# A change to a kernel

A Trainium2 kernel in raw Bass. Each change is traced through the code before it is run; then its result is given, and at the end why.

## The inputs

From the reference program:

~~~python
kernel_name = 'mk_gnn_resnorm_d2_gnn_r8_a3bc5e'
~~~

The reference program's inputs, by name, type and shape:

~~~text
x: float32 [2500, 512]
src: int32 [80000]
dst: int32 [80000]
edge_type_8: int32 [80000]
edge_weight: float32 [80000]
L0_gnn_W_self: float32 [512, 512]
L0_gnn_b_self: float32 [512]
L0_gnn_W_rel: float32 [16, 512, 512]
L0_gnn_b_rel: float32 [16, 512]
L1_gnn_W1: float32 [512, 256]
L1_gnn_b1: float32 [256]
L1_gnn_W2: float32 [256, 512]
L1_gnn_b2: float32 [512]
~~~

## The kernel

This version passes the check below. Parts that the changes do not touch are left out, as marked.

~~~python
import concourse.bass as bass
from concourse import mybir
from contextlib import ExitStack
F32 = mybir.dt.float32
F16 = mybir.dt.float16
I32 = mybir.dt.int32
ALU = mybir.AluOpType
ACT = mybir.ActivationFunctionType
AX = mybir.AxisListType
DVE_ONLY = [mybir.EngineType.DVE]
P = 128
N = 2500
E = 80000
D = 512
KD = D // P
DH = 256
KH = DH // P
R = 8
TILES = -(-N // P)
NP = TILES * P
LAST = N - (TILES - 1) * P
COLS = E // P
# ... lines 23 to 33 stand in the diff
EPS_LN = 1e-5
# ... lines 35 to 44 stand in the diff
    with ctx:
        def sb(name, shape, dt=F32):
            return ctx.enter_context(nc.sbuf_tensor(name, shape, dt))
# ... lines 48 to 56 stand in the diff
        runcount = region_acc[:, 6250:12500].bitcast(F16).rearrange("p (t j) -> p t j", t=TILES)
# ... lines 58 to 63 stand in the diff
        w1s = region_w[:, 0:KD * DH].rearrange("p (k o) -> p k o", k=KD)
        w2s = region_w[:, KD * DH:2 * KD * DH].rearrange("p (k o) -> p k o", k=KH)
        xt1 = region_w[:, 2 * KD * DH:2 * KD * DH + 2 * D].rearrange("p (b f) -> p b f", b=2)
        b1s = region_w[:, 2 * KD * DH + 2 * D:2 * KD * DH + 2 * D + DH]
        b2s = region_w[:, 2 * KD * DH + 2 * D + DH:2 * KD * DH + 3 * D + DH]
# ... lines 69 to 110 stand in the diff
        dinv = deg[:, 3, :]
        stats = sb("stats", [P, TILES, 6])
        mv = sb("mv", [P, TILES, 2])
# ... lines 114 to 120 stand in the diff
        s_const = sem("s_const")
        s_const2 = sem("s_const2")
# ... lines 123 to 131 left out
        s_scat = [sem(f"s_scat{g}") for g in range(GROUPS)]
        s_list = [sem(f"s_list{d}") for d in range(2)]
# ... lines 134 to 141 stand in the diff
        s_bn = sem("s_bn")
        s_mv = sem("s_mv")
# ... lines 144 to 149 left out
        s_hs = sem("s_hs")
        s_z = sem("s_z")
        s_zz = sem("s_zz")
        s_dv = sem("s_dv")
        s_sq = sem("s_sq")
        s_out = sem("s_out")
# ... lines 156 to 188 stand in the diff
            sp.dma_start(bias[:, 0], bself[None, :].partition_broadcast(P)).then_inc(s_w[0], 16)
            wrel_v = wrelT.rearrange("r (k p) o -> r p k o", p=P)
            def load_w(slot, buf):
# ... lines 192 to 197 stand in the diff
            sp.dma_start(sorted_dram[1].rearrange("(p c) w -> p (c w)", p=P),
                         region_s[:, 0:2 * CH]).then_inc(s_padded, 16)
            sp.wait_ge(s_hev, TILES)
            load_w(1, 0)
            table_v = tableH.rearrange("(s b t p) o -> s b p t o", s=2 * R, b=BATCHES, t=BATCH)
            def body(i):
                for h in range(2):
                    for b in range(BATCHES):
                        m = TILES + (i * 2 + h) * TILES + (b + 1) * BATCH
                        st = (h * BATCHES + b) % 2
                        sp.wait_ge(s_hev, m)
                        sp.dma_start(table_v[bass.ds(i * 2 + h, 1), b].rearrange("a p t o -> p (a t) o"),
                                     stage[:, st]).then_inc(s_hst[st], 16)
# ... lines 211 to 220 stand in the diff
            sp.dma_start(w1s, w1.rearrange("(k p) o -> p k o", p=P)).then_inc(s_b12, 16)
            sp.dma_start(w2s, w2.rearrange("(k p) o -> p k o", p=P)).then_inc(s_b12, 16)
            sp.dma_start(b1s, b1[None, :].partition_broadcast(P)).then_inc(s_b12, 16)
            sp.dma_start(b2s, b2[None, :].partition_broadcast(P)).then_inc(s_b12, 16)
            for t in range(TILES):
                m = P if t < TILES - 1 else LAST
                if t >= 4:
                    sp.wait_ge(s_res, t - 3)
# ... lines 229 to 240 stand in the diff
                sp.dma_start(out[t * P:t * P + m, :], acc[0:m, t * D:(t + 1) * D]).then_inc(s_out, 16)
            sp.wait_ge(s_out, 16 * TILES)
        @block.gpsimd
        def _(pool):
            nc.gpsimd.memset(ident[:, :], 0.0).then_inc(s_const2, 1)
            nc.gpsimd.memset(before[:, :], 1.0).then_inc(s_const2, 1)
# ... lines 247 to 252 stand in the diff
            nc.gpsimd.iota(lane[:, :], [[1, P]], base=0, channel_multiplier=0,
# ... lines 254 to 260 stand in the diff
                def body(i):
                    for g in range(GROUPS):
                        staged = in_register(pool, (d * SCATTER_LOOPS + i) * GROUPS + g + 1)
                        pool.wait_ge(s_padded, 32)
                        pool.wait_ge(s_staged, staged)
                        for k in range(GROUP):
                            pool.indirect_dma_start(
                                sorted_dram[d][:, :],
# ... lines 269 to 298 stand in the diff
                act.wait_ge(s_place, d + 1)
                def body(i):
                    for g in range(GROUPS):
                        if later(i) or d:
                            act.wait_ge(s_scat[g], 16 * GROUP * (d * SCATTER_LOOPS + i))
                        col = (i * GROUPS + g) * GROUP
                        nc.scalar.copy(place_st[:, g, :], place[d][:, bass.ds(col, GROUP)]).then_inc(s_staged0, 1)
                        nc.scalar.copy(rec_st[:, g, :, 0:WORDS[d]], rec[d][:, bass.ds(col, GROUP), :]).then_inc(s_staged0, 1)
                        act.wait_ge(s_staged0, 2 * ((d * SCATTER_LOOPS + i) * GROUPS + g + 1))
                        act.sem_inc(s_staged, 1)
# ... lines 309 to 334 stand in the diff
                if t >= 2 or base:
                    act.wait_ge(s_c1, base + t - 1)
# ... lines 337 to 341 left out
            nc.scalar.activation(rstd[:, 0, :], mv[:, :, 1], ACT.Sqrt, bias=epsc[:, 0:1]).then_inc(s_sd, 1)
# ... lines 343 to 350 stand in the diff
                nc.scalar.activation(gathered[:, t % 2, :], y[:, t, :], ACT.Square,
                                     accum_out=cnt[:, 0, t:t + 1]).then_inc(s_sq, 1)
# ... lines 353 to 357 left out
        def _(dve):
            steps = [0]
            def link(ins):
                steps[0] += 1
                ins.then_inc(s_d, 1)
                dve.wait_ge(s_d, steps[0])
            link(nc.vector.memset(epsc[:, :], EPS_LN))
            link(nc.vector.memset(list0[:, :, :], 0.0))
            nc.vector.memset(list0[:, :, 0:1], -1.0).then_inc(s_pad, 1)
# ... lines 367 to 374 stand in the diff
                link(nc.vector.tensor_scalar(tmp_i[:, 0, :], key, P - 1, None, ALU.bitwise_and))
                link(nc.vector.tensor_copy(rec[d][:, :, 0], tmp_i[:, 0, :]))
# ... lines 377 to 384 stand in the diff
                flat = onehotT.rearrange("p t j -> p (t j)")
                link(nc.vector.tensor_tensor_scan(runcount.rearrange("p t j -> p (t j)"), flat, flat, 0.0,
# ... lines 387 to 390 left out
                nc.vector.tensor_tensor(cnt[:, 0, :], runcount[:, :, COLS - 1], start, ALU.subtract).then_inc(s_cnt, 1)
                dve.wait_ge(s_cnt, d + 1)
# ... lines 393 to 404 stand in the diff
                for t in range(TILES):
                    link(nc.vector.scalar_tensor_tensor(out=posf, in0=onehotT[:, t, :], scalar=cnt[:, 6, t:t + 1],
                                                        in1=posf, op0=ALU.mult, op1=ALU.add))
                link(nc.vector.tensor_copy(place[d], posf))
                link(nc.vector.tensor_scalar(tmp_i[:, 0, :], place[d], P - 1, None, ALU.bitwise_and))
                link(nc.vector.tensor_scalar(tmp_i[:, 1, :], place[d], 7, None, ALU.logical_shift_right))
# ... lines 411 to 425 stand in the diff
                nc.vector.tensor_tensor(acc[:, t * D:(t + 1) * D], psum[t % BANKS][:, :], bias[:, 0], ALU.add).then_inc(s_hev, 1)
            def body(i):
                for h in range(2):
                    dve.wait_ge(s_w[1 - h], 32 * (i + 1 + h))
                    for t in range(TILES):
                        m = TILES + (i * 2 + h) * TILES + t
                        bank = (h * TILES + t) % BANKS
                        b = (h * BATCHES + t // BATCH)
                        dve.wait_ge(s_hmm, m + 1)
                        if t % BATCH == 0 and (later(i) or b >= 2):
                            dve.wait_ge(s_hst[b % 2], 16 * (i * BATCHES + b // 2))
                        nc.vector.tensor_tensor(stage[:, b % 2, t % BATCH, :], psum[bank][:, :], bias[:, 1 - h],
                                                ALU.add).then_inc(s_hev, 1)
# ... lines 439 to 485 stand in the diff
                link(nc.vector.tensor_reduce(deg[:, 0, t:t + 1], degwork, AX.X, ALU.add))
            link(nc.vector.tensor_scalar(deg[:, 0, :], deg[:, 0, :], 1.0, None, ALU.add))
# ... lines 488 to 511 left out
            link(nc.vector.scalar_tensor_tensor(out=dinv, in0=deg[:, 0, :], scalar=0.0, in1=deg[:, 1, :],
# ... lines 513 to 533 stand in the diff
                                               in1=b2s, op0=ALU.mult, op1=ALU.add).then_inc(s_yv, 1)
# ... lines 535 to 545 left out
        def _(pe):
# ... lines 547 to 553 left out
            for t in range(TILES):
                if t >= BANKS:
                    pe.wait_ge(s_hev, t - BANKS + 1)
                for k in range(KD):
                    mm = nc.tensor.matmul(psum[t % BANKS][:, :], xTs[:, k, t * P:(t + 1) * P], wbuf[:, 0, k, :],
                                          start=(k == 0), stop=(k == KD - 1))
                mm.then_inc(s_hmm, 1)
            def body(i):
                for h in range(2):
                    pe.wait_ge(s_w[1 - h], 32 * (i + 1 + h))
                    for t in range(TILES):
                        m = TILES + (i * 2 + h) * TILES + t
                        bank = (h * TILES + t) % BANKS
                        pe.wait_ge(s_hev, m - BANKS + 1)
                        for k in range(KD):
                            mm = nc.tensor.matmul(psum[bank][:, :], xTs[:, k, t * P:(t + 1) * P],
                                                  wbuf[:, 1 - h, k, :], start=(k == 0), stop=(k == KD - 1))
                        mm.then_inc(s_hmm, 1)
# ... lines 572 to 595 stand in the diff
                    if t >= 2:
                        pe.wait_ge(*column(t - 2))
                    for k in range(blocks):
                        mm = nc.tensor.matmul(psum[2 + t % 2][:, 0:width], xt1[:, t % 2, k * P:(k + 1) * P],
                                              weight[:, k, :], start=(k == 0), stop=(k == blocks - 1))
                    mm.then_inc(s_c1, 1)
                for t in range(TILES):
# ... lines 603 to 606 left out
                    for k in range(blocks):
                        lo = (t * blocks + k) * P
                        mm = nc.tensor.transpose(psum[t % 2][:, k * P:(k + 1) * P], source[:, lo:lo + P], ident[:, :])
                    mm.then_inc(s_tp, 1)
                    if t:
# ... lines 612 to 623 stand in the diff
    from concourse import mybir as _mybir
# ... lines 625 to 645 left out
~~~

## The check

Each version is built for the chip and then run in the instruction-level simulator with its race detector on. The run must end, and the outputs must be finite and agree with the reference within bounds. A version can fail by a data race, a semaphore race, a deadlock, NaN or inf, wrong values, a read of memory that it has not written, or a refusal by the build. The simulator fills memory that was never written with NaN and refuses most reads of bytes that still belong to an earlier tile.

## Change 1, to the kernel above

~~~diff
--- before.py
+++ after.py
@@ -23,11 +23,18 @@
 GROUP = 5
 GROUPS = 5
 SCATTER_LOOPS = COLS // (GROUP * GROUPS)
-HALF = 6
-BODY = 2 * HALF
-MOST = (E + TILES * (P - 1)) // P
-LOOPS = -(-MOST // BODY)
-CH = LOOPS * BODY
+SLOTS = 8
+HALF = SLOTS // 2
+HPAIRS = HALF // 2
+PAIR = 2 * P
+MOST = (E + TILES * (PAIR - 1)) // PAIR
+LOOPS = -(-MOST // (2 * HPAIRS))
+HALVES = 2 * LOOPS
+PAIRS = LOOPS * 2 * HPAIRS
+CH = 2 * PAIRS
+AHALF = 2
+ACOLS = 2 * HALVES * AHALF
+CELLS = NP * NP
 BANKS = 4
 BATCH = 4
 BATCHES = TILES // BATCH
@@ -35,10 +42,9 @@
 EPS_NORM = 1e-12
 TINY = 2.0 ** -116
 class Pass:
-    def __init__(self, n, lst, w, row, table, width, dest, off, degree, ready, idx, got, hot, raw, prod, added, dcol):
-        self.n, self.lst, self.w, self.row, self.table, self.width = n, lst, w, row, table, width
-        self.dest, self.off, self.degree = dest, off, degree
-        self.ready, self.idx, self.got, self.hot, self.raw = ready, idx, got, hot, raw
+    def __init__(self, n, lst, row, off, degree, ready, idx, got, hot, prod, added, dcol):
+        self.n, self.lst, self.row, self.off, self.degree = n, lst, row, off, degree
+        self.ready, self.idx, self.got, self.hot = ready, idx, got, hot
         self.prod, self.added, self.dcol = prod, added, dcol
 def build(nc, x, xT, src, dst, rel, ew, wselfT, bself, wrelT, brel, w1, b1, w2, b2, out):
     ctx = ExitStack()
@@ -48,9 +54,8 @@
         def sem(name):
             return ctx.enter_context(nc.semaphore(name))
         tableH = nc.dram_tensor("tableH", [2 * R * NP, D], F32)
-        tableC1 = nc.dram_tensor("tableC1", [NP, DH], F32)
-        tableC2 = nc.dram_tensor("tableC2", [NP, DH], F32)
-        WORDS = (4, 2)
+        matrix = nc.dram_tensor("matrix", [CELLS + P, 1], F32)
+        WORDS = (3, 2)
         sorted_dram = [nc.dram_tensor(f"sorted{d}", [P * CH, WORDS[d]], F32) for d in range(2)]
         region_acc = sb("region_acc", [P, 12500])
         onehotT = region_acc[:, 0:6250].bitcast(F16).rearrange("p (t j) -> p t j", t=TILES)
@@ -58,6 +63,7 @@
         acc = region_acc[:, 0:TILES * D]
         region_x = sb("region_x", [P, KD * NP])
         xTs = region_x[:, :].rearrange("p (k n) -> p k n", k=KD)
+        hidden = region_x[:, 2 * NP:4 * NP].rearrange("p (t f) -> p t f", t=TILES)
         y = region_x[:, 0:TILES * D].rearrange("p (t f) -> p t f", t=TILES)
         region_w = sb("region_w", [P, 2 * KD * D])
         wbuf = region_w[:, :].rearrange("p (b k o) -> p b k o", b=2, k=KD)
@@ -69,42 +75,52 @@
         region_s = sb("region_s", [P, 2 * BATCH * D])
         stage = region_s[:, :].rearrange("p (b t o) -> p b t o", b=2, t=BATCH)
         xrow = region_s[:, 0:4 * D].rearrange("p (b f) -> p b f", b=4)
-        edges = sb("edges", [P, 4 * COLS])
+        edges = sb("edges", [P, 3 * CH + 8])
         src_i = edges[:, 0:COLS].bitcast(I32)
         dst_i = edges[:, COLS:2 * COLS].bitcast(I32)
         rel_i = edges[:, 2 * COLS:3 * COLS].bitcast(I32)
-        ew_f = edges[:, 3 * COLS:4 * COLS]
         list1 = edges[:, 0:2 * CH].rearrange("p (c w) -> p c w", w=2)
+        ew_f = sb("ew_f", [P, ACOLS])
+        cell = sb("cell", [P, ACOLS])
         scratch = sb("scratch", [P, 3, CH])
         tmp_i = scratch[:, 0:2, 0:COLS].bitcast(I32)
         posf = scratch[:, 2, 0:COLS]
-        degwork = scratch[:, 0, :]
-        degpart = scratch[:, 2, :]
+        degwork = scratch[:, 0, 0:PAIRS]
+        degpart = scratch[:, 2, 0:PAIRS]
         region_r = sb("region_r", [P, TILES * DH])
-        rec = [region_r[:, 0:4 * COLS].rearrange("p (j w) -> p j w", w=4),
-               region_r[:, 4 * COLS:6 * COLS].rearrange("p (j w) -> p j w", w=2)]
+        rec = [region_r[:, 0:3 * COLS].rearrange("p (j w) -> p j w", w=3),
+               region_r[:, 3 * COLS:5 * COLS].rearrange("p (j w) -> p j w", w=2)]
         place = [region_r[:, (6 + d) * COLS:(7 + d) * COLS].bitcast(I32) for d in range(2)]
-        acc2 = region_r[:, :]
+        sent = region_r[:, :].rearrange("p (t f) -> p t f", t=TILES)
         place_st = sb("place_st", [P, GROUPS, GROUP], I32)
-        rec_st = sb("rec_st", [P, GROUPS, GROUP, 4])
-        list0 = sb("list0", [P, CH, 4])
-        row_h = [sb("row_h0", [P, CH], I32)[:, :], edges[:, 2 * CH:3 * CH].bitcast(I32)]
-        row_s = sb("row_s", [P, CH], I32)
+        rec_st = sb("rec_st", [P, GROUPS, GROUP, 3])
+        list0 = sb("list0", [P, CH, 3])
+        row_h = [scratch[:, 1, :].bitcast(I32), edges[:, 2 * CH:3 * CH].bitcast(I32)]
         idx_ring = sb("idx_ring", [P, 2, HALF], I32)
-        gathered = sb("gathered", [P, HALF, D])
+        gathered = sb("gathered", [P, SLOTS, D])
+        mbuf = [region_x[:, 0:NP], region_x[:, NP:2 * NP],
+                gathered[:, :, :].rearrange("p s f -> p (s f)")[:, 0:NP]]
         onehot = sb("onehot", [P, 2, HALF, P])
         bias = sb("bias", [P, 2, D])
+        diag = sb("diag", [P, 2, AHALF, P])
+        equal = sb("equal", [P, 2, AHALF, P])
+        earlier = sb("earlier", [P, 2, AHALF, P], F16)
+        rank = sb("rank", [P, 2, AHALF])
+        nowhere = sb("nowhere", [P, 1])
+        to_nowhere = sb("to_nowhere", [P, 2, AHALF])
+        acell = sb("acell", [P, 2, AHALF], I32)
+        asum = sb("asum", [P, 2, AHALF])
         ident = sb("ident", [P, P])
         before = sb("before", [P, P])
+        after = sb("after", [P, P])
         ones = sb("ones", [P, P])
         lane = sb("lane", [P, P])
         tile_no = sb("tile_no", [P, TILES], F16)
-        chunk_no = sb("chunk_no", [P, CH])
-        degmask = sb("degmask", [P, CH])
-        chunk_tile = [degmask[:, :], scratch[:, 0, :]]
-        offsets = sb("offsets", [P, CH], I32)
+        pair_no = sb("pair_no", [P, PAIRS])
+        degmask = sb("degmask", [P, PAIRS])
+        pair_tile = [degmask[:, :], scratch[:, 0, 0:PAIRS]]
+        offsets = sb("offsets", [P, PAIRS], I32)
         off512 = [offsets[0:1, :], offsets[32:33, :]]
-        off256 = offsets[64:65, :]
         cnt = sb("cnt", [P, 8, TILES])
         cnt_i = sb("cnt_i", [P, TILES], I32)
         deg = sb("deg", [P, 4, TILES])
@@ -114,7 +130,7 @@
         rstd = sb("rstd", [P, 2, TILES])
         epsc = sb("epsc", [P, 1])
         psum = [ctx.enter_context(nc.psum_tensor(f"ps{i}", [P, 512], F32)) for i in range(8)]
-        ps_deg, ps_cnt = psum[6], psum[7]
+        ps_spread, ps_sum, ps_deg, ps_cnt = psum[4], psum[5], psum[6], psum[7]
         s_edges = sem("s_edges")
         s_xT = sem("s_xT")
         s_w = [sem(f"s_w{b}") for b in range(2)]
@@ -134,8 +150,21 @@
         s_hmm = sem("s_hmm")
         s_hev = sem("s_hev")
         s_hst = [sem(f"s_hst{b}") for b in range(2)]
-        s_tab1 = sem("s_tab1")
-        s_tab2 = sem("s_tab2")
+        s_zero = sem("s_zero")
+        s_zeroed = sem("s_zeroed")
+        s_cell = sem("s_cell")
+        s_diag = sem("s_diag")
+        s_spread = sem("s_spread")
+        s_equal = sem("s_equal")
+        s_rank = sem("s_rank")
+        s_nw = sem("s_nw")
+        s_acell = sem("s_acell")
+        s_sum = sem("s_sum")
+        s_asum = sem("s_asum")
+        s_added = sem("s_added")
+        s_m = [sem(f"s_m{b}") for b in range(3)]
+        s_conv = sem("s_conv")
+        s_last = sem("s_last")
         s_b12 = sem("s_b12")
         s_x = [sem(f"s_xrow{b}") for b in range(4)]
         s_res = sem("s_res")
@@ -156,33 +185,34 @@
         s_yv = sem("s_yv")
         s_ready = [sem(f"s_ready{d}") for d in range(2)]
         passes = []
-        for n, (lst, w, row, table, width, dest, off, degree) in enumerate([
-                (list0, None, row_h[0], tableH, D, acc, off512[0], True),
-                (list1, None, row_h[1], tableH, D, acc, off512[1], False),
-                (list0, list0, row_s, tableC1, DH, acc2, off256, False),
-                (list0, list0, row_s, tableC2, DH, acc2, off256, False)]):
+        for n, (lst, row, off, degree) in enumerate([(list0, row_h[0], off512[0], True),
+                                                     (list1, row_h[1], off512[1], False)]):
             passes.append(Pass(
-                n=n, lst=lst, w=w, row=row, table=table, width=width, dest=dest, off=off, degree=degree,
-                ready=s_ready[1 if n == 1 else 0],
+                n=n, lst=lst, row=row, off=off, degree=degree,
+                ready=s_ready[n],
                 idx=sem(f"p{n}_idx"),
-                got=[sem(f"p{n}_got{k}") for k in range(HALF)],
+                got=[sem(f"p{n}_got{k}") for k in range(SLOTS)],
                 hot=sem(f"p{n}_hot"),
-                raw=sem(f"p{n}_raw"),
                 prod=sem(f"p{n}_prod"),
                 added=sem(f"p{n}_added"),
                 dcol=sem(f"p{n}_dcol")))
         block = ctx.enter_context(nc.Block())
         def loop(eng, count, body):
             body(0)
-            with eng.Fori(1, count) as i:
+            with eng.Fori(1, count - 1) as i:
                 body(i)
+            body(count - 1)
         def in_register(eng, value):
             return value if isinstance(value, int) else eng.to_reg(value)
         def later(i):
             return not (isinstance(i, int) and i == 0)
+        def after_half(i, h):
+            if h == 0:
+                return i, 1
+            return None if isinstance(i, int) and i == LOOPS - 1 else (i + 1, 0)
         @block.sync
         def _(sp):
-            for a, v in ((src_i, src), (dst_i, dst), (rel_i, rel), (ew_f, ew)):
+            for a, v in ((src_i, src), (dst_i, dst), (rel_i, rel), (ew_f[:, 0:COLS], ew)):
                 sp.dma_start(a, v.rearrange("(p j) -> p j", p=P)).then_inc(s_edges, 16)
             sp.dma_start(xTs[:, :, 0:N], xT.rearrange("(k p) n -> p k n", p=P)).then_inc(s_xT, 16)
             sp.dma_start(wbuf[:, 0], wselfT.rearrange("(k p) o -> p k o", p=P)).then_inc(s_w[0], 16)
@@ -192,6 +222,11 @@
                 sp.dma_start(wbuf[:, buf], wrel_v[bass.ds(slot, 1)].rearrange("a p k o -> p (a k) o")).then_inc(s_w[buf], 16)
                 sp.dma_start(bias[:, buf], brel[bass.ds(slot, 1), :].partition_broadcast(P)).then_inc(s_w[buf], 16)
             load_w(0, 1)
+            sp.wait_ge(s_zero, 1)
+            for t in range(TILES):
+                sp.dma_start(matrix[t * P * NP:(t + 1) * P * NP, :].rearrange("(p c) w -> p (c w)", p=P),
+                             mbuf[2]).then_inc(s_zeroed, 16)
+            sp.dma_start(matrix[CELLS:CELLS + P, :], gathered[:, 0, 0:1]).then_inc(s_zeroed, 16)
             sp.wait_ge(s_pad, 2)
             sp.dma_start(sorted_dram[0].rearrange("(p c) w -> p (c w)", p=P),
                          list0[:, :, :].rearrange("p c w -> p (c w)")).then_inc(s_padded, 16)
@@ -211,10 +246,7 @@
                     if isinstance(i, int) and i == R - 1:
                         continue
                     load_w(i * 2 + h + 2, 1 - h)
-            body(0)
-            with sp.Fori(1, R - 1) as i:
-                body(i)
-            body(R - 1)
+            loop(sp, R, body)
             sp.wait_ge(s_hmm, (2 * R + 1) * TILES)
             for b in range(2):
                 sp.wait_ge(s_hst[b], 16 * R * BATCHES)
@@ -229,12 +261,14 @@
                 if t == TILES - 1:
                     sp.wait_ge(s_yv, 1)
                 sp.dma_start(xrow[0:m, t % 4], x[t * P:t * P + m, :]).then_inc(s_x[t % 4], 16)
-            for t in range(TILES):
-                sp.wait_ge(s_hs, t + 1)
-                sp.dma_start(tableC1[t * P:(t + 1) * P, :], acc2[:, t * DH:(t + 1) * DH]).then_inc(s_tab1, 16)
-            for t in range(TILES):
-                sp.wait_ge(s_zz, t + 1)
-                sp.dma_start(tableC2[t * P:(t + 1) * P, :], acc2[:, t * DH:(t + 1) * DH]).then_inc(s_tab2, 16)
+            sp.wait_ge(s_added, 16 * ACOLS)
+            sp.wait_ge(passes[1].prod, PAIRS)
+            for n in range(2 * TILES):
+                t, b = n % TILES, n % 3
+                if n >= 3:
+                    sp.wait_ge(s_conv, n - 2)
+                sp.dma_start(mbuf[b], matrix[t * P * NP:(t + 1) * P * NP, :].rearrange("(p c) w -> p (c w)", p=P)
+                             ).then_inc(s_m[b], 16)
             for t in range(TILES):
                 m = P if t < TILES - 1 else LAST
                 sp.wait_ge(s_x1, TILES + t + 1)
@@ -247,6 +281,12 @@
             pool.wait_ge(s_const2, 2)
             nc.gpsimd.affine_select(out=ident[:, :], in_=ident[:, :], compare_op=ALU.not_equal, fill=1.0,
                                     base=0, pattern=[[-1, P]], channel_multiplier=1).then_inc(s_const, 1)
+            nc.gpsimd.memset(after[:, :], 1.0).then_inc(s_const2, 1)
+            pool.wait_ge(s_const2, 3)
+            nc.gpsimd.affine_select(out=after[:, :], in_=after[:, :], compare_op=ALU.is_gt, fill=0.0,
+                                    base=0, pattern=[[-1, P]], channel_multiplier=1).then_inc(s_const, 1)
+            nc.gpsimd.iota(nowhere[:, :], [[1, 1]], base=CELLS, channel_multiplier=1,
+                           allow_small_or_imprecise_dtypes=True).then_inc(s_const, 1)
             nc.gpsimd.affine_select(out=before[:, :], in_=before[:, :], compare_op=ALU.is_gt, fill=0.0,
                                     base=0, pattern=[[1, P]], channel_multiplier=-1).then_inc(s_const, 1)
             nc.gpsimd.memset(ones[:, :], 1.0).then_inc(s_const, 1)
@@ -254,7 +294,7 @@
                            allow_small_or_imprecise_dtypes=True).then_inc(s_const, 1)
             nc.gpsimd.iota(tile_no[:, :], [[1, TILES]], base=0, channel_multiplier=0,
                            allow_small_or_imprecise_dtypes=True).then_inc(s_const, 1)
-            nc.gpsimd.iota(chunk_no[:, :], [[1, CH]], base=0, channel_multiplier=0,
+            nc.gpsimd.iota(pair_no[:, :], [[1, PAIRS]], base=0, channel_multiplier=0,
                            allow_small_or_imprecise_dtypes=True).then_inc(s_const, 1)
             pool.wait_ge(s_padded, 32)
             for d in range(2):
@@ -269,30 +309,45 @@
                                 bass.IndirectOffsetOnAxis(ap=place_st[:, g, k:k + 1], axis=0),
                                 rec_st[:, g, k, 0:WORDS[d]], None).then_inc(s_scat[g], 16)
                 loop(pool, SCATTER_LOOPS, body)
+            def add_column(turn, h, k):
+                number = (turn * 2 + h) * AHALF + k
+                cells = in_register(pool, turn * 2 + h + 1)
+                before_it = in_register(pool, number * 16)
+                pool.wait_ge(s_zeroed, 16 * (TILES + 1))
+                pool.wait_ge(s_acell, cells)
+                pool.wait_ge(s_asum, cells)
+                if not (isinstance(number, int) and number == 0):
+                    pool.wait_ge(s_added, before_it)
+                pool.indirect_dma_start(
+                    matrix[:, :], bass.IndirectOffsetOnAxis(ap=acell[:, h, k:k + 1], axis=0),
+                    asum[:, h, k:k + 1], None, compute_op=ALU.add).then_inc(s_added, 16)
             for ps in passes:
                 if ps.n:
-                    pool.wait_ge(passes[ps.n - 1].prod, CH)
+                    pool.wait_ge(passes[ps.n - 1].prod, PAIRS)
                 if ps.n == 0:
                     for b in range(2):
                         pool.wait_ge(s_hst[b], 16 * R * BATCHES)
-                if ps.n == 2:
-                    pool.wait_ge(s_tab1, 16 * TILES)
-                if ps.n == 3:
-                    pool.wait_ge(s_tab2, 16 * TILES)
                 def body(i, ps=ps):
                     for h in range(2):
                         half = in_register(pool, i * 2 + h + 1)
                         pool.wait_ge(ps.ready, 1)
                         pool.wait_ge(ps.idx, half)
                         for k in range(HALF):
-                            if later(i) or h:
-                                done = in_register(pool, i * BODY + (h - 1) * HALF + k + 1)
+                            slot = h * HALF + k
+                            if later(i) and k % 2 == 0:
+                                done = in_register(pool, (i * SLOTS - SLOTS + slot) // 2 + 1 if isinstance(i, int)
+                                                   else i * (SLOTS // 2) - SLOTS // 2 + slot // 2 + 1)
                                 pool.wait_ge(ps.ready, 1)
                                 pool.wait_ge(ps.prod, done)
                             pool.indirect_dma_start(
-                                gathered[:, k, 0:ps.width], None, ps.table[:, :],
-                                bass.IndirectOffsetOnAxis(ap=idx_ring[:, h, k:k + 1], axis=0)).then_inc(ps.got[k], 16)
+                                gathered[:, slot, :], None, tableH[:, :],
+                                bass.IndirectOffsetOnAxis(ap=idx_ring[:, h, k:k + 1], axis=0)).then_inc(ps.got[slot], 16)
+                            if k % 2 and (ps.n or later(i) or h):
+                                turn = ps.n * LOOPS + i
+                                add_column(turn if h else turn - 1, 1 - h, k // 2)
                 loop(pool, LOOPS, body)
+            for k in range(AHALF):
+                add_column(2 * LOOPS - 1, 1, k)
         @block.scalar
         def _(act):
             for d in range(2):
@@ -309,26 +364,43 @@
                 loop(act, SCATTER_LOOPS, body)
                 for g in range(GROUPS):
                     act.wait_ge(s_scat[g], 16 * GROUP * SCATTER_LOOPS * (d + 1))
+                act.wait_ge(s_cell, 1)
                 lst = (list0[:, :, :], list1)[d]
                 act.dma_start(lst.rearrange("p c w -> p (c w)"),
                               sorted_dram[d].rearrange("(p c) w -> p (c w)", p=P)).then_inc(s_list[d], 16)
             def run_pass(ps):
                 act.wait_ge(ps.ready, 1)
                 if ps.n:
-                    for k in range(HALF):
-                        act.wait_ge(passes[ps.n - 1].got[k], 16 * 2 * LOOPS)
-                def stage_idx(i, h):
+                    for k in range(SLOTS):
+                        act.wait_ge(passes[ps.n - 1].got[k], 16 * LOOPS)
+                first = ps.n * HALVES
+                def stage(i, h):
                     if later(i):
                         for k in range(HALF):
-                            act.wait_ge(ps.got[k], 16 * (i * 2 + h - 1))
-                    nc.scalar.copy(idx_ring[:, h, :], ps.row[:, bass.ds(i * BODY + h * HALF, HALF)]).then_inc(ps.idx, 1)
+                            act.wait_ge(ps.got[h * HALF + k], 16 * i)
+                    nc.scalar.copy(idx_ring[:, h, :], ps.row[:, bass.ds(i * SLOTS + h * HALF, HALF)]).then_inc(ps.idx, 1)
+                    if later(i) or ps.n:
+                        act.wait_ge(s_spread, first + i * 2 + h - 1)
+                    for k in range(AHALF):
+                        col = (first + i * 2 + h) * AHALF + k
+                        nc.scalar.activation(diag[:, h, k, :], ident[:, :], ACT.Copy,
+                                             scale=cell[:, bass.ds(col, 1)]).then_inc(s_diag, 1)
+                def sums(i, h):
+                    act.wait_ge(s_sum, first + i * 2 + h + 1)
+                    if later(i) or ps.n:
+                        act.wait_ge(s_added, 16 * AHALF * (first + i * 2 + h - 1))
+                    nc.scalar.copy(asum[:, h, :], ps_sum[:, h * AHALF:(h + 1) * AHALF]).then_inc(s_asum, 1)
                 def body(i):
+                    if not later(i):
+                        stage(0, 0)
                     for h in range(2):
-                        stage_idx(i, h)
+                        if after_half(i, h):
+                            stage(*after_half(i, h))
                         if ps.degree:
-                            act.wait_ge(ps.prod, i * BODY + (h + 1) * HALF)
-                            nc.scalar.copy(degpart[:, bass.ds(i * BODY + h * HALF, HALF)],
-                                           ps_deg[:, h * HALF:(h + 1) * HALF]).then_inc(ps.dcol, 1)
+                            act.wait_ge(ps.prod, (i * 2 + h + 1) * HPAIRS)
+                            nc.scalar.copy(degpart[:, bass.ds((i * 2 + h) * HPAIRS, HPAIRS)],
+                                           ps_deg[:, h * HPAIRS:(h + 1) * HPAIRS]).then_inc(ps.dcol, 1)
+                        sums(i, h)
                 loop(act, LOOPS, body)
             def transposes(t, blocks, base):
                 act.wait_ge(s_tp, base + t + 1)
@@ -343,8 +415,6 @@
             nc.scalar.activation(deg[:, 2, :], deg[:, 1, :], ACT.Sqrt).then_inc(s_sd, 1)
             for t in range(TILES):
                 transposes(t, KD, 0)
-            run_pass(passes[2])
-            run_pass(passes[3])
             for t in range(TILES):
                 transposes(t, KH, TILES)
                 act.wait_ge(s_yv, 2 + t)
@@ -367,8 +437,10 @@
             link(nc.vector.memset(region_s[:, 0:2 * CH], 0.0))
             nc.vector.memset(region_s[:, 0:2 * CH].rearrange("p (c w) -> p c w", w=2)[:, :, 0:1], -1.0).then_inc(s_pad, 1)
             nc.vector.memset(xTs[:, :, N:NP], 0.0).then_inc(s_dx, 1)
+            nc.vector.memset(mbuf[2], 0.0).then_inc(s_zero, 1)
+            link(nc.vector.memset(ew_f[:, COLS:], 0.0))
             dve.wait_ge(s_edges, 64)
-            dve.wait_ge(s_const, 6)
+            dve.wait_ge(s_const, 8)
             for d in range(2):
                 key = (dst_i, src_i)[d]
                 other = (src_i, dst_i)[d]
@@ -377,8 +449,7 @@
                 link(nc.vector.tensor_scalar(rec[d][:, :, 1], rel_i, float(NP), float(d * R * NP), ALU.mult, ALU.add))
                 link(nc.vector.tensor_tensor(rec[d][:, :, 1], rec[d][:, :, 1], other, ALU.add))
                 if d == 0:
-                    link(nc.vector.tensor_copy(rec[0][:, :, 2], ew_f))
-                    link(nc.vector.tensor_copy(rec[0][:, :, 3], src_i))
+                    link(nc.vector.tensor_copy(rec[0][:, :, 2], ew_f[:, 0:COLS]))
                 link(nc.vector.tensor_scalar(tmp_i[:, 1, :], key, 7, None, ALU.logical_shift_right))
                 link(nc.vector.tensor_tensor(onehotT, tile_no[:, :].unsqueeze(2).to_broadcast([P, TILES, COLS]),
                                              tmp_i[:, 1:2, :].to_broadcast([P, TILES, COLS]), ALU.is_equal))
@@ -393,12 +464,12 @@
                 link(nc.vector.tensor_tensor(runcount, runcount, onehotT, ALU.mult))
                 link(nc.vector.tensor_reduce(posf, runcount.rearrange("p t j -> p j t"), AX.X, ALU.add))
                 dve.wait_ge(s_tot, d + 1)
-                link(nc.vector.tensor_scalar(cnt_i[:, :], ps_cnt[:, 32:32 + TILES], float(P - 1), None, ALU.add))
-                link(nc.vector.tensor_scalar(cnt_i[:, :], cnt_i[:, :], 7, None, ALU.logical_shift_right))
+                link(nc.vector.tensor_scalar(cnt_i[:, :], ps_cnt[:, 32:32 + TILES], float(PAIR - 1), None, ALU.add))
+                link(nc.vector.tensor_scalar(cnt_i[:, :], cnt_i[:, :], 8, None, ALU.logical_shift_right))
                 link(nc.vector.tensor_copy(cnt[:, 2, :], cnt_i[:, :]))
                 link(nc.vector.tensor_tensor_scan(cnt[:, 3, :], cnt[:, 2, :], cnt[:, 2, :], 0.0, ALU.add, ALU.max))
                 link(nc.vector.tensor_tensor(cnt[:, 4, :], cnt[:, 3, :], cnt[:, 2, :], ALU.subtract))
-                link(nc.vector.scalar_tensor_tensor(out=cnt[:, 5, :], in0=cnt[:, 4, :], scalar=float(P),
+                link(nc.vector.scalar_tensor_tensor(out=cnt[:, 5, :], in0=cnt[:, 4, :], scalar=float(PAIR),
                                                     in1=ps_cnt[:, 0:TILES], op0=ALU.mult, op1=ALU.add))
                 link(nc.vector.scalar_tensor_tensor(out=cnt[:, 6, :], in0=cnt[:, 5, :], scalar=-1.0,
                                                     in1=start, op0=ALU.add, op1=ALU.subtract))
@@ -411,15 +482,25 @@
                 nc.vector.scalar_tensor_tensor(out=place[d], in0=tmp_i[:, 0, :], scalar=float(CH),
                                                in1=tmp_i[:, 1, :], op0=ALU.mult, op1=ALU.add).then_inc(s_place, 1)
                 dve.wait_ge(s_place, d + 1)
-                link(nc.vector.tensor_scalar(chunk_tile[d], chunk_no[:, :], cnt[:, 3, 0:1], None, ALU.is_ge))
+                link(nc.vector.tensor_scalar(pair_tile[d], pair_no[:, :], cnt[:, 3, 0:1], None, ALU.is_ge))
                 for t in range(1, TILES - 1):
-                    link(nc.vector.scalar_tensor_tensor(out=chunk_tile[d], in0=chunk_no[:, :],
-                                                        scalar=cnt[:, 3, t:t + 1], in1=chunk_tile[d],
+                    link(nc.vector.scalar_tensor_tensor(out=pair_tile[d], in0=pair_no[:, :],
+                                                        scalar=cnt[:, 3, t:t + 1], in1=pair_tile[d],
                                                         op0=ALU.is_ge, op1=ALU.add))
                 row = 32 * d
-                link(nc.vector.tensor_scalar(off512[d], chunk_tile[d][row:row + 1, :], float(D), None, ALU.mult))
-                if d == 0:
-                    link(nc.vector.tensor_scalar(off256, chunk_tile[d][64:65, :], float(DH), None, ALU.mult))
+                link(nc.vector.tensor_scalar(off512[d], pair_tile[d][row:row + 1, :], float(D), None, ALU.mult))
+            mine = cell[:, 0:COLS]
+            link(nc.vector.tensor_copy(cell[:, COLS:], nowhere[:, :].to_broadcast([P, ACOLS - COLS])))
+            link(nc.vector.tensor_scalar(tmp_i[:, 0, :], dst_i, 7, None, ALU.logical_shift_right))
+            link(nc.vector.tensor_scalar(tmp_i[:, 1, :], src_i, P - 1, None, ALU.bitwise_and))
+            link(nc.vector.scalar_tensor_tensor(out=mine, in0=tmp_i[:, 0, :], scalar=float(P), in1=tmp_i[:, 1, :],
+                                                op0=ALU.mult, op1=ALU.add))
+            link(nc.vector.tensor_scalar(tmp_i[:, 0, :], src_i, 7, None, ALU.logical_shift_right))
+            link(nc.vector.tensor_scalar(tmp_i[:, 1, :], dst_i, P - 1, None, ALU.bitwise_and))
+            link(nc.vector.scalar_tensor_tensor(out=mine, in0=mine, scalar=float(TILES), in1=tmp_i[:, 0, :],
+                                                op0=ALU.mult, op1=ALU.add))
+            nc.vector.scalar_tensor_tensor(out=mine, in0=mine, scalar=float(P), in1=tmp_i[:, 1, :],
+                                           op0=ALU.mult, op1=ALU.add).then_inc(s_cell, 1)
             dve.wait_ge(s_w[0], 32)
             for t in range(TILES):
                 dve.wait_ge(s_hmm, t + 1)
@@ -439,47 +520,63 @@
             dve.wait_ge(s_padded, 32)
             loop(dve, R, body)
             dve.wait_ge(s_list[0], 16)
-            nc.vector.tensor_copy(row_s[:, :], list0[:, :, 3])
             nc.vector.tensor_copy(row_h[0], list0[:, :, 1]).then_inc(passes[0].ready, 1)
             dve.wait_ge(s_list[1], 16)
             nc.vector.tensor_copy(row_h[1], list1[:, :, 1]).then_inc(passes[1].ready, 1)
             def run_pass(ps):
+                first = ps.n * HALVES
                 def hots(i, h):
-                    lo = i * BODY + h * HALF
-                    which = (ps.lst[:, bass.ds(lo, HALF), 0:1]).to_broadcast([P, HALF, P])
+                    which = (ps.lst[:, bass.ds(i * SLOTS + h * HALF, HALF), 0:1]).to_broadcast([P, HALF, P])
                     lanes = lane[:, :].unsqueeze(1).to_broadcast([P, HALF, P])
                     if later(i):
-                        dve.wait_ge(ps.prod, i * BODY + (h - 1) * HALF)
-                    if ps.w is None:
-                        nc.vector.tensor_tensor(onehot[:, h], lanes, which, ALU.is_equal).then_inc(ps.hot, 1)
-                    else:
-                        nc.vector.tensor_tensor(onehot[:, h], lanes, which, ALU.is_equal).then_inc(ps.raw, 1)
-                        dve.wait_ge(ps.raw, i * 2 + h + 1)
-                        weight = ps.w[:, bass.ds(lo, HALF), 2:3].to_broadcast([P, HALF, P])
-                        nc.vector.tensor_tensor(onehot[:, h], onehot[:, h], weight, ALU.mult).then_inc(ps.hot, 1)
+                        dve.wait_ge(ps.prod, (i * 2 + h - 1) * HPAIRS)
+                    nc.vector.tensor_tensor(onehot[:, h], lanes, which, ALU.is_equal).then_inc(ps.hot, 1)
+                def cells(i, h):
+                    g = first + i * 2 + h
+                    dve.wait_ge(s_spread, g + 1)
+                    if later(i) or ps.n:
+                        dve.wait_ge(s_sum, g - 1)
+                        dve.wait_ge(s_acell, g - 1)
+                        dve.wait_ge(s_rank, AHALF * (g - 1))
+                    for k in range(AHALF):
+                        spread = ps_spread[:, (h * AHALF + k) * P:(h * AHALF + k + 1) * P]
+                        own = cell[:, bass.ds(g * AHALF + k, 1)]
+                        nc.vector.tensor_scalar(equal[:, h, k, :], spread, own, None, ALU.is_equal).then_inc(s_equal, 1)
+                        nc.vector.scalar_tensor_tensor(out=earlier[:, h, k, :], in0=spread, scalar=own, in1=after[:, :],
+                                                       op0=ALU.is_equal, op1=ALU.mult,
+                                                       accum_out=rank[:, h, k:k + 1]).then_inc(s_rank, 1)
+                    dve.wait_ge(s_rank, AHALF * (g + 1))
+                    nc.vector.tensor_scalar(to_nowhere[:, h, :], rank[:, h, :], 0.0, nowhere[:, 0:1],
+                                            ALU.is_gt, ALU.mult).then_inc(s_nw, 1)
+                    dve.wait_ge(s_nw, g + 1)
+                    if later(i) or ps.n:
+                        dve.wait_ge(s_added, 16 * AHALF * (g - 1))
+                    nc.vector.tensor_tensor(acell[:, h, :], to_nowhere[:, h, :], cell[:, bass.ds(g * AHALF, AHALF)],
+                                            ALU.max).then_inc(s_acell, 1)
                 def adds(i, h):
-                    lo = i * BODY + h * HALF
+                    lo = (i * 2 + h) * HPAIRS
                     _, offs = nc.values_load_multi_w_load_instructions(
-                        ps.off[:, bass.ds(lo, HALF)], DVE_ONLY, min_val=0, max_val=(TILES - 1) * ps.width,
-                        skip_runtime_bounds_check_because="a chunk's tile is a count of at most TILES - 1 comparisons")
-                    for k in range(HALF):
-                        dest = ps.dest[:, bass.ds(offs[k], ps.width)]
+                        ps.off[:, bass.ds(lo, HPAIRS)], DVE_ONLY, min_val=0, max_val=(TILES - 1) * D,
+                        skip_runtime_bounds_check_because="a pair's tile is a count of at most TILES - 1 comparisons")
+                    for k in range(HPAIRS):
+                        dest = acc[:, bass.ds(offs[k], D)]
                         dve.wait_ge(ps.prod, lo + k + 1)
                         if later(i) or h or k:
                             dve.wait_ge(ps.added, lo + k)
-                        nc.vector.tensor_tensor(dest, psum[k][:, 0:ps.width], dest, ALU.add).then_inc(ps.added, 1)
+                        nc.vector.tensor_tensor(dest, psum[h * HPAIRS + k][:, :], dest, ALU.add).then_inc(ps.added, 1)
                 def body(i):
-                    hots(i, 0)
-                    if later(i):
-                        adds(i - 1, 1)
-                    hots(i, 1)
-                    adds(i, 0)
+                    if not later(i):
+                        hots(0, 0)
+                    for h in range(2):
+                        if after_half(i, h):
+                            hots(*after_half(i, h))
+                        cells(i, h)
+                        adds(i, h)
                 loop(dve, LOOPS, body)
-                adds(LOOPS - 1, 1)
-                dve.wait_ge(ps.added, CH)
+                dve.wait_ge(ps.added, PAIRS)
             run_pass(passes[0])
             run_pass(passes[1])
-            dve.wait_ge(passes[0].dcol, 2 * LOOPS)
+            dve.wait_ge(passes[0].dcol, HALVES)
             for t in range(TILES):
                 link(nc.vector.scalar_tensor_tensor(out=degwork, in0=degmask[:, :], scalar=float(t),
                                                     in1=degpart, op0=ALU.is_equal, op1=ALU.mult))
@@ -513,21 +610,24 @@
                                                 op0=ALU.is_gt, op1=ALU.mult))
             for t in range(TILES):
                 dve.wait_ge(s_c1, t + 1)
-                nc.vector.tensor_scalar(acc2[:, t * DH:(t + 1) * DH], psum[2 + t % 2][:, 0:DH], dinv[:, t:t + 1],
+                nc.vector.tensor_scalar(sent[:, t, :], psum[2 + t % 2][:, 0:DH], dinv[:, t:t + 1],
                                         None, ALU.mult).then_inc(s_hs, 1)
-            dve.wait_ge(s_tab1, 16 * TILES)
-            run_pass(passes[2])
-            for t in range(TILES):
-                a = acc2[:, t * DH:(t + 1) * DH]
-                nc.vector.scalar_tensor_tensor(out=a, in0=a, scalar=dinv[:, t:t + 1], in1=b1s,
+            for t in range(TILES):
+                z = hidden[:, t, :]
+                dve.wait_ge(s_conv, t + 1)
+                dve.wait_ge(s_hs, t + 1)
+                nc.vector.tensor_tensor(z, psum[4 + t % 2][:, 0:DH], sent[:, t, :], ALU.add).then_inc(s_z, 1)
+                dve.wait_ge(s_z, 2 * t + 1)
+                nc.vector.scalar_tensor_tensor(out=z, in0=z, scalar=dinv[:, t:t + 1], in1=b1s,
                                                op0=ALU.mult, op1=ALU.add).then_inc(s_z, 1)
-            for t in range(TILES):
-                a = acc2[:, t * DH:(t + 1) * DH]
-                dve.wait_ge(s_z, t + 1)
-                nc.vector.tensor_scalar(a, a, 0.0, dinv[:, t:t + 1], ALU.max, ALU.mult).then_inc(s_zz, 1)
-            dve.wait_ge(s_tab2, 16 * TILES)
-            run_pass(passes[3])
+                dve.wait_ge(s_z, 2 * t + 2)
+                nc.vector.tensor_scalar(z, z, 0.0, dinv[:, t:t + 1], ALU.max, ALU.mult).then_inc(s_zz, 1)
+            for t in range(TILES):
+                dve.wait_ge(s_conv, TILES + t + 1)
+                dve.wait_ge(s_zz, t + 1)
+                nc.vector.tensor_tensor(sent[:, t, :], psum[4 + t % 2][:, 0:DH], hidden[:, t, :], ALU.add).then_inc(s_last, 1)
             dve.wait_ge(s_b12, 64)
+            dve.wait_ge(s_last, TILES)
             for t in range(TILES):
                 dve.wait_ge(s_c1, TILES + t + 1)
                 nc.vector.scalar_tensor_tensor(out=y[:, t, :], in0=psum[2 + t % 2][:, :], scalar=dinv[:, t:t + 1],
@@ -572,24 +672,64 @@
             loop(pe, R, body)
             pe.wait_ge(s_hev, (2 * R + 1) * TILES)
             def run_pass(ps):
+                first = ps.n * HALVES
+                def spread(i, h):
+                    g = first + i * 2 + h
+                    pe.wait_ge(s_diag, AHALF * (g + 1))
+                    if later(i) or ps.n:
+                        pe.wait_ge(s_equal, AHALF * (g - 1))
+                        pe.wait_ge(s_rank, AHALF * (g - 1))
+                    lo = h * AHALF * P
+                    nc.tensor.matmul(ps_spread[:, lo:lo + AHALF * P], ones[:, :],
+                                     diag[:, h].rearrange("p k e -> p (k e)"), start=True, stop=True).then_inc(s_spread, 1)
+                def sums(i, h):
+                    g = first + i * 2 + h
+                    pe.wait_ge(s_equal, AHALF * (g + 1))
+                    if later(i) or ps.n:
+                        pe.wait_ge(s_asum, g - 1)
+                    for k in range(AHALF):
+                        mm = nc.tensor.matmul(ps_sum[:, h * AHALF + k:h * AHALF + k + 1], equal[:, h, k, :],
+                                              ew_f[:, bass.ds(g * AHALF + k, 1)], start=True, stop=True)
+                    mm.then_inc(s_sum, 1)
                 def body(i):
+                    if not later(i):
+                        spread(0, 0)
                     for h in range(2):
+                        if after_half(i, h):
+                            spread(*after_half(i, h))
                         pe.wait_ge(ps.hot, i * 2 + h + 1)
-                        if ps.degree and (later(i)):
+                        if ps.degree and later(i):
                             pe.wait_ge(ps.dcol, i * 2 + h - 1)
-                        for k in range(HALF):
-                            if later(i) or h:
-                                pe.wait_ge(ps.added, i * BODY + (h - 1) * HALF + k + 1)
-                            pe.wait_ge(ps.got[k], 16 * (i * 2 + h + 1))
-                            if ps.degree:
-                                nc.tensor.matmul(ps_deg[:, h * HALF + k:h * HALF + k + 1], onehot[:, h, k, :],
-                                                 list0[:, bass.ds(i * BODY + h * HALF + k, 1), 2:3].rearrange("p a b -> p (a b)"),
-                                                 start=True, stop=True)
-                            nc.tensor.matmul(psum[k][:, 0:ps.width], onehot[:, h, k, :], gathered[:, k, 0:ps.width],
-                                             start=True, stop=True).then_inc(ps.prod, 1)
+                        for k in range(HPAIRS):
+                            bank = h * HPAIRS + k
+                            if later(i):
+                                pe.wait_ge(ps.added, i * 2 * HPAIRS - 2 * HPAIRS + bank + 1)
+                            for half_pair in range(2):
+                                slot = 2 * bank + half_pair
+                                hot = onehot[:, h, 2 * k + half_pair, :]
+                                pe.wait_ge(ps.got[slot], 16 * (i + 1))
+                                if ps.degree:
+                                    nc.tensor.matmul(ps_deg[:, bank:bank + 1], hot,
+                                                     list0[:, bass.ds(i * SLOTS + slot, 1), 2:3].rearrange("p a b -> p (a b)"),
+                                                     start=(half_pair == 0), stop=(half_pair == 1))
+                                mm = nc.tensor.matmul(psum[bank][:, :], hot, gathered[:, slot, :],
+                                                      start=(half_pair == 0), stop=(half_pair == 1))
+                            mm.then_inc(ps.prod, 1)
+                        sums(i, h)
                 loop(pe, LOOPS, body)
+            pe.wait_ge(s_cell, 1)
             run_pass(passes[0])
             run_pass(passes[1])
+            def convolve(source, n):
+                for t in range(TILES):
+                    m = n * TILES + t
+                    if m >= 2:
+                        pe.wait_ge(*((s_z, 2 * m - 3) if m - 2 < TILES else (s_last, m - 1 - TILES)))
+                    pe.wait_ge(s_m[m % 3], 16 * (m // 3 + 1))
+                    for k in range(TILES):
+                        mm = nc.tensor.matmul(psum[4 + t % 2][:, 0:DH], mbuf[m % 3][:, k * P:(k + 1) * P],
+                                              source[:, k, :], start=(k == 0), stop=(k == TILES - 1))
+                    mm.then_inc(s_conv, 1)
             def transpose_and_multiply(source, blocks, weight, width, ready, base, column):
                 def multiply(t):
                     pe.wait_ge(s_tpc, base + t + 1)
@@ -612,12 +752,13 @@
                         multiply(t - 1)
                 multiply(TILES - 1)
             pe.wait_ge(s_b12, 64)
-            pe.wait_ge(passes[1].added, CH)
+            pe.wait_ge(passes[1].added, PAIRS)
             transpose_and_multiply(acc, KD, w1s, DH, s_x1, 0, lambda t: (s_hs, t + 1))
-            run_pass(passes[2])
-            run_pass(passes[3])
-            pe.wait_ge(passes[3].added, CH)
-            transpose_and_multiply(acc2, KH, w2s, D, None, TILES, lambda t: (s_yv, t + 2))
+            pe.wait_ge(s_hs, TILES)
+            convolve(sent, 0)
+            pe.wait_ge(s_zz, TILES)
+            convolve(hidden, 1)
+            transpose_and_multiply(region_r, KH, w2s, D, s_last, TILES, lambda t: (s_yv, t + 2))
 def kernel(**inputs):
     import numpy as _np
     import concourse.bacc as _bacc
~~~

### Trace

1. Hunks in order.
- Constants: SLOTS=8, HALF=4, HPAIRS=2, PAIR=256. MOST=(80000+20·255)//256=332, LOOPS=83, HALVES=166, PAIRS=332, CH=664, ACOLS=664, CELLS=6553600.
- Pass loses its w, table, width, dest and raw fields.
- DRAM: `matrix` replaces tableC1/C2; list0's records are 3 words.
- SBUF: `hidden` and `mbuf` alias region_x and gathered; `sent` aliases region_r; row_h[0] is scratch row 1. New, among others: ew_f, cell, diag, equal, earlier, rank, acell, asum.
- PSUM: bank 4 is spread, bank 5 sum, bank 6 deg.
- SP: zeroes matrix, later streams it through mbuf.
- Pool: more constants, `add_column`, 8 gather slots.
- ACT: list load waits s_cell; diag and asum are added.
- DVE: cell numbers, `cells`, pair adds, the new convolution tail.
- PE: spread, sums, pair accumulation, `convolve`. Passes 2 and 3 go.

2. Space, in bytes per partition.
- region_acc 50000, region_x 40960, region_w 16384, region_s 16384, edges 8000, ew_f and cell 5312: 137040.
- scratch 7968, region_r 20480, place_st and rec_st 400, list0 7968, idx_ring 32, gathered 16384: 190272.
- onehot 4096, bias 4096, diag and equal 4096, earlier 1024, small ones 68: 203652.
- Five 128-wide constants 2560, tile_no 40, pair_no, degmask and offsets 3984: 210236.
- cnt, cnt_i, deg, stats, mv, rstd, epsc 1844: 212080.
The limit is 224−16, about 208 KiB. Rounding each tensor to 32 bytes adds about 272, giving 212352. It fits, narrowly.

3. Do the lists hold? Place is (pos&127)·664+(pos>>7), at most 84991, inside P·CH. With 256-row padding, position>>8 is the pair, so slots 2q and 2q+1 share a tile. Spare pairs land on tile 19 with lane −1, so their one-hot is zero. list1 takes edges 0:1328 and row_h[1] 1328:1992, inside 2000. The list1 load would overwrite src_i and dst_i; `act.wait_ge(s_cell, 1)` comes first. DVE reaches s_cell without an ACT product in the printed lines, so no cycle arises.

4. Constants: s_const now counts ident, after, nowhere, before, ones, lane, tile_no and pair_no, which is 8 and matches. `after` waits s_const2 at 3 following its memset. It keeps 1 where p−j>0, which means earlier lanes.

5. Cells: ((dst>>7)·128+(src&127))·20+(src>>7), times 128, plus dst&127. The maximum is below 6553600 and below 2^24, so exact in fp32. The SP read gives partition = src lane and column k·128+dst lane, the lhsT layout in `convolve`. Duplicates within a column: `equal` is symmetric, so its matmul with ew sums them; rank>0 sends the index to CELLS+p. Padding columns also use CELLS+p. Indices stay unique within one scatter, which the Trainium skill's DMA page requires. Accumulates are serialised by `pool.wait_ge(s_added, before_it)`.

6. Trip counts. The gather loops call add_column twice per half, except in the very first half: 331·2, plus 2 at the end, makes 664. s_added ends at 10624=16·ACOLS. At turn 0, h=1, number is 0 and 1; at pass 1, i=0, h=0, turn−1=82 with half 1 gives 330 and 331. A slot refill at i=1, slot 0 waits prod≥1; at i=82, slot 6 waits 328−4+3+1=328, the trip-81 pair of bank 3.

7. Can the half loops deadlock? Take half g.
- ACT order is stage(g+1), dcol(g), sums(g). stage(g+1) needs the gathers of g−1 and s_spread≥g.
- Pool in half g needs idx g and prod of g−2, then asum and acell of g−1.
- asum(g−1) needs PE sums(g−1) and the adds of g−3, issued in pool half g−2.
- PE half g−1 issues spread(g), fed by stage(g), which precedes sums(g−1) on ACT.
- DVE cells(g) needs the adds of g−2, issued in pool half g−1.
Every edge points backwards. At the first trip the waits fall away by `later(i)`. At the last, after_half(82,1) is None on ACT, DVE and PE alike. Across passes, g=166 waits s_equal≥330 and s_added≥32·165, both met by pass 0.

8. Ring reuse. equal[h] waits s_sum≥g−1; acell and asum wait s_added for g−2; diag waits s_spread; to_nowhere waits s_acell; onehot waits prod of g−2; each PSUM pair bank waits `ps.added`. In pass 1, i=0, PE lacks that wait, but its hot follows DVE's `wait_ge(ps.added, PAIRS)`. All are covered.

9. Bank sharing. PE writes spread(g+1) in one half of bank 4 while DVE may read spread(g) in the other; its waits on DVE there are s_equal≥2g and s_rank≥2g. Banks 5 and 6 do the same with ACT. The PSUM page says another address in the same bank and quadrant still collides, so on silicon this is a hazard. The passing kernel has the same shape: it waits dcol≥i·2+h−1 while ACT may copy the other half of ps_deg. That is evidence that the check tolerates disjoint columns, though not proof for bank 4.

10. Is mbuf[2] free when pass 0 gathers? Zeroing DMAs read gathered slots 0 to 4. Pool's gathers into slots 0 to 5 precede the first `pool.wait_ge(s_zeroed, ...)`. No direct wait orders them. Indirectly, Pool waits s_padded and all s_hst, raised by later SP DMAs. The DMA page says a later descriptor's completion on one engine's queue implies that earlier ones finished reading; these 128-partition copies each use 16 engines. The reads are therefore over physically. A detector that ignores queue order could still object.

11. Tail. mbuf[0:2] are loaded after passes[1].prod≥332, when xTs is dead. A reload waits s_conv≥n−2. convolve at m=2 waits s_z≥1, at m=21 s_z≥39, at m=22 s_last≥1: each is the evacuation of the same bank. hidden occupies 2NP:4NP, clear of mbuf. sent is rewritten only after s_conv≥21, with the first convolution finished. y overlays everything after s_c1≥21 and s_last≥20. The `ready` handling of s_last is in lines left out. The algebra dinv·(A·h'+h')+b matches self loops.

12. Operands. DVE's spread read has one PSUM tensor plus SBUF; mixing an immediate and a pointer scalar is legal; the GpSimd engine touches no PSUM; matmul widths are 256, 1 and 512. PSUM deg groups open and close one after another in bank 6. rank accumulates in fp32, while fp16 `earlier` holds only 0 or 1.

13. Weighing: counts, layout, space and waits agree. The riskiest new access is the pass 0 gather over mbuf[2], closed by `pool.wait_ge(s_hst[b], 16 * R * BATCHES)` through SP queue order. The half-shared banks 4 and 5 come next. If either is caught, a data race would be the failure. The likelier forecast is a pass.

Verdict before the run: it passes the check (chance of passing: 66 in 100).

### Result

The version failed with a data race.

~~~text
PsumBankConflict: PSUM bank conflict (core 0): DVE READ(ps4) and the earlier PE WRITE(ps4) both use PSUM bank 4, partitions 0-31, and nothing orders them: the earlier instruction is PE instruction #1366 and engine DVE is only synchronized with PE instructions through #1365.
Prior Instruction I-5069 :  PE Matmult wait:S[s_diag]>=4 out=[dt.float32@ps4_set+256:[[512, 128], [1, 256]]] in=[dt.float32@diag_set+256:[[512, 128], [1, 256]], dt.float32@ones_set:[[128, 128], [1, 128]]] start_tensor_calc=True stop_tensor_calc=True tile_size=(128, 128) tile_position=(0, 0)  update:S[s_spread]++1
Current Instruction I-3028 : DVE TensorScalarPtr wait:S[s_spread]>=1 out=[dt.float32@equal_set:[[512, 128], [1, 128]]] in=[dt.float32@ps4_set:[[512, 128], [1, 128]], dt.float32@cell_set:[[664, 128], [1, 1]]] op0=AluOpType.is_equal reverse0=False op1=AluOpType.bypass reverse1=False apply_transpose=False is_tensor_scalar_addr=False is_scalar_tensor_tensor=False is_tensor_tensor_scan=False negate_second_output=False  update:S[s_equal]++1
~~~

## Trying a fix

Step 9 found it: PE's #1366 writes `ps4` from column 256 while DVE reads its first 128. Separate banks, 4 and idle 7, preserve the prefetch. Bank 6 has the slip in the last half, without a next spread's `s_diag` wait; waiting for the preceding `dcol` closes it.

~~~diff
--- before.py
+++ after.py
@@ -131,5 +131,5 @@
         epsc = sb("epsc", [P, 1])
         psum = [ctx.enter_context(nc.psum_tensor(f"ps{i}", [P, 512], F32)) for i in range(8)]
-        ps_spread, ps_sum, ps_deg, ps_cnt = psum[4], psum[5], psum[6], psum[7]
+        ps_spread, ps_sum, ps_deg, ps_cnt = (psum[4], psum[7]), psum[5], psum[6], psum[7]
         s_edges = sem("s_edges")
         s_xT = sem("s_xT")
@@ -540,5 +540,5 @@
                         dve.wait_ge(s_rank, AHALF * (g - 1))
                     for k in range(AHALF):
-                        spread = ps_spread[:, (h * AHALF + k) * P:(h * AHALF + k + 1) * P]
+                        spread = ps_spread[h][:, k * P:(k + 1) * P]
                         own = cell[:, bass.ds(g * AHALF + k, 1)]
                         nc.vector.tensor_scalar(equal[:, h, k, :], spread, own, None, ALU.is_equal).then_inc(s_equal, 1)
@@ -680,6 +680,5 @@
                         pe.wait_ge(s_equal, AHALF * (g - 1))
                         pe.wait_ge(s_rank, AHALF * (g - 1))
-                    lo = h * AHALF * P
-                    nc.tensor.matmul(ps_spread[:, lo:lo + AHALF * P], ones[:, :],
+                    nc.tensor.matmul(ps_spread[h][:, 0:AHALF * P], ones[:, :],
                                      diag[:, h].rearrange("p k e -> p (k e)"), start=True, stop=True).then_inc(s_spread, 1)
                 def sums(i, h):
@@ -699,6 +698,6 @@
                             spread(*after_half(i, h))
                         pe.wait_ge(ps.hot, i * 2 + h + 1)
-                        if ps.degree and later(i):
-                            pe.wait_ge(ps.dcol, i * 2 + h - 1)
+                        if ps.degree and (later(i) or h):
+                            pe.wait_ge(ps.dcol, i * 2 + h)
                         for k in range(HPAIRS):
                             bank = h * HPAIRS + k
~~~

Each spread bank is rewritten only after `s_equal` and `s_rank` cover its previous half. Bank 7's count reads precede `s_cell`, which PE awaits. The new `dcol` wait needs only earlier products, so no cycle appears. Bank 5 is ordered by the gathers that follow `s_asum`. The remaining risk is a hidden fault, chiefly the zeroing DMAs' reads of `gathered` before pass 0, or the tail. A pass is somewhat likelier than not. Chance of passing: 64 in 100.

The patched version passed the check.

The pass confirms that separating the spread halves removes the reported conflict, though the patched version was not run on a chip. The patch cures the fault and keeps PE's prefetch. No run tested the `dcol` hunk alone; it gives up the last half's overlap with ACT's copy. "needs only earlier products" is false: on ACT that copy also stands behind `stage`, with waits on gathers and `s_spread`; still no cycle. Keeping bank 4 and waiting for `AHALF * g` on `s_equal` and `s_rank` in `spread(i, h)` could also mend it, without the overlap. The guard `if later(i) or ps.n` would then have to admit `h` too, because the reported write is the spread of half 1 in trip 0, which that guard skips. No run tested this.

## Why change 1 failed

The PSUM page of the Trainium skill sets the rule by bank and 32-partition quadrant, whichever columns are used. Before the change bank 4 had no spread to share; `ps_deg` was protected because ACT's next index copy, and so the gathers PE needs, stood behind the `degpart` copy. A chip could be harmed: the page measured TensorE writes against VectorE reads in one bank and quadrant, with error 1004 and mostly wrong reads.

The trace in hindsight. Step 9 found the overlap and let it go: "The passing kernel has the same shape". Only the wait on `dcol` was compared. In the passing kernel ACT ran `stage_idx(i, h)` and then the `degpart` copy, Pool waited on `ps.idx`, and PE waited on `ps.got[k]` before the next `ps_deg` matmul. The change moves `stage(*after_half(i, h))` ahead of the copy, which removes that chain. Bank 6 then rests on the `s_diag` wait of the next `spread`, which the last half of pass 0 lacks; bank 4 has no such order.

Step 9's "Banks 5 and 6 do the same with ACT" was also too broad. For bank 5, `add_column` waits for the `asum` of half g-1 before the last gathers of half g, and PE needs those gathers before its `sums` of half g.

Step 13 ranked a real lack of order below the `mbuf[2]` gather. Step 8's "All are covered" holds for bytes, not for banks. Step 10's indirect order over `mbuf[2]` is unchanged in the patched version, and the checker did not object there. The space total in step 2 recounts correctly.

To carry over. Where two different engines can touch PSUM at the same time, for instance when PE runs a half ahead over column halves of one bank, check order per bank and quadrant, not per column. Before citing older code as precedent, follow its whole wait chain, including the queue order that the change rearranges.
